# A change to a kernel

A Trainium2 kernel in Tile for eight cores. Each change is traced through the code before it is run; then its result is given, and at the end why.

## The inputs

From the reference program:

~~~python
kernel_name = 'mk_audio_tower_d1_tok_audfeat2048_r4_d5baf7'
~~~

The reference program's inputs, by name, type and shape, before any split over the cores:

~~~text
x: bfloat16 [8, 750, 320]
L0_tok_ln_pre_g: bfloat16 [640]
L0_tok_ln_pre_b: bfloat16 [640]
L0_tok_router_w: bfloat16 [8, 640]
L0_tok_router_b: bfloat16 [8]
L0_tok_shared_w12: bfloat16 [256, 640]
L0_tok_shared_w3: bfloat16 [512, 128]
L0_tok_experts_w12: bfloat16 [8, 256, 640]
L0_tok_experts_w3: bfloat16 [8, 512, 128]
L0_tok_ln_post_g: bfloat16 [512]
L0_tok_ln_post_b: bfloat16 [512]
L0_attn_Wq: bfloat16 [2048, 512]
L0_attn_bq: bfloat16 [2048]
L0_attn_Wk: bfloat16 [512, 512]
L0_attn_bk: bfloat16 [512]
L0_attn_Wv: bfloat16 [512, 512]
L0_attn_bv: bfloat16 [512]
L0_attn_Wo: bfloat16 [512, 2048]
L0_ffn_gate_w: bfloat16 [8, 512]
L0_ffn_w_gate: bfloat16 [8, 512, 352]
L0_ffn_w_up: bfloat16 [8, 512, 352]
L0_ffn_w_down: bfloat16 [8, 352, 512]
L0_ffn_shgate_w: bfloat16 [512]
L0_ffn_shw_gate: bfloat16 [512, 704]
L0_ffn_shw_up: bfloat16 [512, 704]
L0_ffn_shw_down: bfloat16 [704, 512]
~~~

## The kernel

This version passes the check below. Lines that stand in the diff are not repeated here, as marked.

~~~python
# ... lines 1 to 4 stand in the diff
F32 = mybir.dt.float32
F16 = mybir.dt.float16
ACT = mybir.ActivationFunctionType
ALU = mybir.AluOpType
AX = mybir.AxisListType
T = 375
NT = [128, 128, 119]
E = 8
HF = 352
HS = 704
CAP = 128
NS = E * CAP
LIM = 128
def input_shard_spec():
    return {"x": (("core_a", "core_b", "hbm"), None, None)}
def kernel(tc, ins, outs):
    nc = tc.nc
    out = outs[0]
    x = ins["x"]
    with tc.sbuf_pool(name="w", bufs=1) as wp, tc.sbuf_pool(name="c", bufs=1) as cp, \
            tc.sbuf_pool(name="s", bufs=2) as sp, tc.psum_pool(name="ps", bufs=1) as psp, \
            tc.tile_pool(name="dram", bufs=1, space=bass.MemoryType.DRAM) as dp:
        def bank(tag, bufs, shape, dt):
            t = psp.tile([128, 512 if dt == F32 else 1024], dt, name=tag, tag=tag, bufs=bufs)
            f = 1
            for v in shape[1:]:
                f *= v
            t = t[0:shape[0], 0:f]
            return t.rearrange("p (a b) -> p a b", a=shape[1]) if len(shape) == 3 else t
        def mm(shape, dt=F32):
            return bank("mm", 4, shape, dt)
        def acct(shape, dt=F32):
            return bank("acc", 3, shape, dt)
        def sm(shape, dt=F32):
            return bank("sm", 1, shape, dt)
        aw = tc.alloc_tile_pool(name="aw", bufs=1)
        tp = tc.alloc_tile_pool(name="tok", bufs=1)
# ... lines 42 to 73 stand in the diff
        wvT = aw.tile([128, 4, 512], BF, name="wvT")
        wqT = aw.tile([128, 4, 2048], BF, name="wqT")
        woT = aw.tile([128, 16, 512], BF, name="woT")
        wgf = wp.tile([128, 4 * E * HF + 32], BF, name="wg")
        wuf = wp.tile([128, 4 * E * HF + 32], BF, name="wu")
        nc.vector.memset(wgf[:, 4 * E * HF:], 0.0)
        nc.vector.memset(wuf[:, 4 * E * HF:], 0.0)
        wg = wgf[:, 0:4 * E * HF].rearrange("p (k e h) -> p k e h", k=4, e=E)
        wu = wuf[:, 0:4 * E * HF].rearrange("p (k e h) -> p k e h", k=4, e=E)
        swg = wp.tile([128, 4, HS], BF, name="swg")
# ... lines 84 to 94 stand in the diff
        nc.sync.dma_start_transpose(out=wvT[:], in_=ins["L0_attn_Wv"][:, :])
        nc.sync.dma_start_transpose(out=wqT[:], in_=ins["L0_attn_Wq"][:, :])
        nc.sync.dma_start_transpose(out=woT[:], in_=ins["L0_attn_Wo"][:, :])
        nc.sync.dma_start(out=swg[:], in_=ins["L0_ffn_shw_gate"].rearrange("(k p) h -> p k h", p=128))
        nc.sync.dma_start(out=swu[:], in_=ins["L0_ffn_shw_up"].rearrange("(k p) h -> p k h", p=128))
        nc.sync.dma_start(out=swd[:, 0:5, :], in_=ins["L0_ffn_shw_down"][0:640, :].rearrange("(k p) h -> p k h", p=128))
        nc.sync.dma_start(out=swd[0:64, 5, :], in_=ins["L0_ffn_shw_down"][640:704, :])
        for k in range(4):
            nc.sync.dma_start(out=wg[:, k, :, :], in_=ins["L0_ffn_w_gate"][:, k * 128:(k + 1) * 128, :].rearrange("e p h -> p e h"))
            nc.sync.dma_start(out=wu[:, k, :, :], in_=ins["L0_ffn_w_up"][:, k * 128:(k + 1) * 128, :].rearrange("e p h -> p e h"))
        def stats(src_chunks, n, eps):
            st = sp.tile([128, len(src_chunks), 6], F32, name="st", bufs=3)
            for c, a in enumerate(src_chunks):
                nc.vector.bn_stats(out=st[:n, c, :], in_=a)
# ... lines 109 to 159 stand in the diff
        nc.scalar.copy(rwT[:], p[:])
        rgb = cp.tile([128, 2, 5, 8], F32, name="rgb")
        rg = cp.tile([128, 5, 32], BF, name="rg")
        for v in range(2):
            nc.gpsimd.tensor_tensor(out=rgb[:, v], in0=rwT[:], in1=colv[:, v * 5:v * 5 + 5].unsqueeze(2).to_broadcast([128, 5, 8]), op=ALU.mult)
            nc.gpsimd.tensor_copy(rg[:, :, v * 16:v * 16 + 8], rgb[:, v])
            nc.gpsimd.tensor_tensor(out=rg[:, :, v * 16 + 8:v * 16 + 16], in0=rgb[:, v], in1=rg[:, :, v * 16:v * 16 + 8], op=ALU.subtract)
        xT = tp.tile([128, 5, 384], BF, name="xT", tag="xa")
        for k in range(5):
            p = mm([128, 384], BF)
            for i in range(3):
                nc.tensor.transpose(p[:, i * 128:(i + 1) * 128], xt[:, i, k * 128:(k + 1) * 128], idb[:])
            nc.scalar.copy(xT[:, k, :], p[:])
        pr = sm([128, 4, 32])
# ... lines 174 to 183 stand in the diff
                nc.tensor.transpose(p[:, i * 128:(i + 1) * 128], n16[:, i, k * 128:(k + 1) * 128], idh[:])
            if k % 2 == 0:
                nc.scalar.activation(out=nxT[:, k, :], in_=p[:], func=ACT.Identity, scale=colv[:, k:k + 1], bias=colv[:, 5 + k:6 + k])
# ... lines 187 to 208 stand in the diff
        nc.scalar.activation(out=ex[:], in_=ex[:], func=ACT.Exp)
        nc.vector.tensor_tensor(out=mk[:], in0=lg[:], in1=mx[:, :, 1:2].to_broadcast([128, 3, 8]), op=ALU.is_ge)
        nc.vector.tensor_reduce(out=z[:], in_=ex[:], axis=AX.X, op=ALU.add)
        nc.vector.tensor_mul(ex[:], ex[:], mk[:])
# ... lines 213 to 219 stand in the diff
            g = mm([128, T])
            u = mm([128, T])
            for k in range(5):
# ... lines 223 to 241 stand in the diff
        va = cp.tile([128, 3, 4, 130], BF, name="va")
        nc.gpsimd.memset(va[:, :, :, 128:130], 1.0)
        h = cp.tile([128, 3, 512], F32, name="h", tag="hn")
        def w3_stage(i):
            n = NT[i]
            acc = acct([128, 512])
            for q, e in enumerate(order):
                nc.tensor.matmul(acc[:n, :], lhsT=actT[:, e, i * 128:i * 128 + n], rhs=w3T[:, 0, e * 512:(e + 1) * 512],
                                 start=q == 0, stop=q == 8)
            mv, rs = stats([acc[:n, :]], n, 1e-6)
            nc.vector.scalar_tensor_tensor(out=h[:n, i, :], in0=acc[:n, :], scalar=mv[:n, 0:1], in1=pg[:n, :],
                                           op0=ALU.subtract, op1=ALU.mult)
# ... lines 254 to 260 stand in the diff
            for k in range(4):
# ... lines 262 to 279 stand in the diff
            kv_stage(i)
        tp.release()
        wdp = tc.alloc_tile_pool(name="wdp", bufs=1)
        tp2 = tc.alloc_tile_pool(name="att", bufs=1)
        wd = wdp.tile([128, E, 3, 512], BF, name="wd")
        for j in range(2):
            nc.sync.dma_start(out=wd[:, :, j, :], in_=ins["L0_ffn_w_down"][:, j * 128:(j + 1) * 128, :].rearrange("e p h -> p e h"))
        nc.sync.dma_start(out=wd[0:96, :, 2, :], in_=ins["L0_ffn_w_down"][:, 256:352, :].rearrange("e p h -> p e h"))
        attT = tp2.tile([128, 16, 384], BF, name="attT")
        sqT = tp2.tile([128, 8, T], BF, name="sqT")
        kv = cp.tile([128, 4, 130], BF, name="kv")
        def kv_group(g):
            pkv = acct([128, 130])
            for i in range(3):
                n = NT[i]
                nc.tensor.matmul(pkv[:], lhsT=sk[:n, i, g * 128:(g + 1) * 128], rhs=va[:n, i, g, :], start=i == 0, stop=i == 2)
            nc.vector.tensor_copy(kv[:, g, :], pkv[:])
        def q_head(hh):
            pq = mm([128, T])
            for k in range(4):
                nc.tensor.matmul(pq[:], lhsT=wqT[:, k, hh * 128:(hh + 1) * 128], rhs=lT[:, k, 0:T], start=k == 0, stop=k == 3)
            eq = sp.tile([128, T], BF, name="eq")
            nc.scalar.activation(out=eq[:], in_=pq[:], func=ACT.Relu, scale=-1.0, bias=nbq[:, hh:hh + 1])
            nc.scalar.activation(out=eq[:], in_=eq[:], func=ACT.Exp, scale=-1.0)
            nc.vector.scalar_tensor_tensor(out=sqT[:, hh % 8, :], in0=pq[:], scalar=bq1[:, hh:hh + 1], in1=eq[:], op0=ALU.add, op1=ALU.max)
        def att_group(g, i):
            n = NT[i]
            pn = sm([128, 4])
            for j in range(4):
                hh = g * 4 + j
                nc.tensor.matmul(pn[:n, j:j + 1], lhsT=sqT[:, hh % 8, i * 128:i * 128 + n], rhs=kv[:, g, 128:129], start=True, stop=True)
            rn = sp.tile([128, 4], F32, name="rn", bufs=3)
            nc.vector.tensor_scalar_add(rn[:n], pn[:n], 1e-6)
            nc.vector.reciprocal(rn[:n], rn[:n])
            po = acct([128, 4, 128])
            for j in range(4):
                hh = g * 4 + j
                nc.tensor.matmul(po[:n, j, :], lhsT=sqT[:, hh % 8, i * 128:i * 128 + n], rhs=kv[:, g, 0:128], start=True, stop=True)
            if n < 128:
                at = tp2.tile([128, 512], BF, name="at2", bufs=2)
                nc.gpsimd.memset(at[96:128, :], 0.0)
            else:
                at = tp2.tile([128, 512], BF, name="at", bufs=3)
            nc.vector.tensor_mul(at[:n, :].rearrange("p (j e) -> p j e", j=4), po[:n],
                                 rn[:n].unsqueeze(2).to_broadcast([n, 4, 128]))
            nc.sync.dma_start_transpose(out=attT[:, g * 4:(g + 1) * 4, i * 128:(i + 1) * 128], in_=at[:])
        for g in range(4):
            q_head(g * 4)
            q_head(g * 4 + 1)
            if g == 0:
                for gg in range(4):
                    kv_group(gg)
            else:
                att_group(g - 1, 0)
            q_head(g * 4 + 2)
            if g > 0:
                att_group(g - 1, 1)
# ... lines 337 to 372 stand in the diff
            nc.vector.tensor_sub(l2lo[:n, :], l2n[:n, :], l2[:n, i, :])
            return l2lo
        def l2_stage(i, l2lo):
            n = NT[i]
            p = mm([128, 4, 128], F16)
            for k in range(4):
                nc.tensor.transpose(p[:, k, :], l2[:, i, k * 128:(k + 1) * 128], idh[:])
            nc.scalar.copy(l2T[:, :, i * 128:(i + 1) * 128], p[:])
            p = mm([128, 4, 128], F16)
            for k in range(4):
                nc.tensor.transpose(p[:, k, :], l2lo[:, k * 128:(k + 1) * 128], idh[:])
            loT = sp.tile([128, 4, 128], F16, name="loT", bufs=2)
            nc.vector.tensor_copy(loT[:], p[:])
            pl = sm([128, 9])
            for k in range(4):
# ... lines 388 to 431 stand in the diff
            g = mm([128, t1 - t0])
            u = mm([128, t1 - t0])
            for k in range(4):
                nc.tensor.matmul(g[:m], lhsT=swg[:, k, sl], rhs=l2T[:, k, t0:t1], start=k == 0, stop=k == 3)
            for k in range(4):
                nc.tensor.matmul(u[:m], lhsT=swu[:, k, sl], rhs=l2T[:, k, t0:t1], start=k == 0, stop=k == 3)
            s = sp.tile([128, 384], BF, name="s", bufs=3)
            nc.scalar.activation(out=s[:m, 0:t1 - t0], in_=g[:m], func=ACT.Silu)
            nc.vector.tensor_mul(shT[:m, j, t0:t1], s[:m, 0:t1 - t0], u[:m])
        for j in range(6):
            shared_gu(j, 0, 256)
            if j == 2:
                l2_stage(2, lo2)
        for j in range(6):
            shared_gu(j, 256, T)
        pt = sm([128, 8])
        for j in range(3):
            nc.tensor.matmul(pt[:], lhsT=ones[:NT[j], :], rhs=msk[:NT[j], j, :], start=j == 0, stop=j == 2)
        cnt = cp.tile([128, 1], F32, name="cnt")
        cnti = cp.tile([128, 1], mybir.dt.int32, name="cnti")
        nc.vector.tensor_reduce(out=cnt[:], in_=pt[:], axis=AX.X, op=ALU.max)
        nc.vector.tensor_copy(cnti[:], cnt[:])
        def shared_down(i):
            n = NT[i]
            acc = acct([128, 512])
            for j in range(6):
# ... lines 458 to 465 stand in the diff
            for (dst, wf) in ((g, wgf), (u, wuf)):
                for j in range(3):
                    for k in range(4):
                        c = (k * E + e) * HF + j * 128
                        nc.tensor.matmul(dst[:, j * 128:(j + 1) * 128], lhsT=wf[:, c:c + 128], rhs=xgT[:, k, e * CAP:(e + 1) * CAP],
                                         start=k == 0, stop=k == 3)
            s = sp.tile([128, 384], BF, name="s", bufs=3)
            nc.scalar.activation(out=s[:], in_=g[:], func=ACT.Silu)
            a = sp.tile([128, 384], BF, name="a", bufs=3)
            nc.vector.tensor_mul(a[:], s[:], u[:])
            return a
        def expert_down(e, a):
            y = acct([128, 512])
            for j in range(3):
                m = min(128, HF - j * 128)
                nc.tensor.matmul(y[:], lhsT=a[:m, j * 128:(j + 1) * 128], rhs=wd[:m, e, j, :], start=j == 0, stop=j == 2)
            ys = sp.tile([128, 512], BF, name="ys", bufs=3)
            if e % 2 == 0:
                nc.scalar.copy(ys[:], y[:])
            else:
                nc.vector.tensor_copy(ys[:], y[:])
            nc.sync.dma_start(out=yd[e * CAP:(e + 1) * CAP, :], in_=ys[:])
        prev = None
        for e in range(E):
            a = expert_gu(e)
            if prev is not None:
                expert_down(e - 1, prev)
            prev = a
        shared_down(0)
        expert_down(E - 1, prev)
        shared_down(1)
        shared_down(2)
        for i in range(3):
            n = NT[i]
# ... lines 500 to 506 stand in the diff
            fw = sp.tile([128, 2], F32, name="fw")
            fo = sp.tile([128, 2, 8], F32, name="fo")
# ... lines 509 to 522 stand in the diff
                    m = min(128, HF - j * 128)
                    sl = slice(j * 128, j * 128 + m)
                    g = mm([128, T])
                    u = mm([128, T])
                    for k in range(4):
                        nc.tensor.matmul(g[:m], lhsT=wg[:, k, e, sl], rhs=l2T[:, k, 0:T], start=k == 0, stop=k == 3)
                    for k in range(4):
# ... lines 530 to 536 stand in the diff
                    nc.scalar.activation(out=s[:m, 0:T], in_=g[:m], func=ACT.Silu)
                    a = sp.tile([128, 384], BF, name="a", bufs=3)
                    nc.vector.tensor_mul(a[:m, 0:T], s[:m, 0:T], u[:m])
                    nc.vector.tensor_mul(a[:m, 0:T], a[:m, 0:T], cbs[:m])
                    for i in range(3):
                        n = NT[i]
                        nc.tensor.matmul(acc[i][:n, :], lhsT=a[:m, i * 128:i * 128 + n], rhs=wd[:m, e, j, :],
                                         start=e == 0 and j == 0, stop=e == E - 1 and j == 2)
            for i in range(3):
                n = NT[i]
                nc.vector.tensor_add(h2[:n, i, :], acc[i][:n, :], h2[:n, i, :])
# ... lines 548 to 565 stand in the diff
~~~

## The check

Each version is built for the chip and then run in the instruction-level simulator with its race detector on. The run must end, and the outputs must be finite and agree with the reference within bounds. A version can fail by a data race, a semaphore race, a deadlock, NaN or inf, wrong values, a read of memory that it has not written, or a refusal by the build. The simulator fills memory that was never written with NaN and refuses most reads of bytes that still belong to an earlier tile. Tile gives a tile its slot at its first write; tiles of one tag take their slots in the order in which the code first writes them, while other ready work may be reordered; a deadlock over slots is found when the kernel is built.

## Change 1, to the kernel above

~~~diff
--- before.py
+++ after.py
@@ -1,4 +1,4 @@
-from concourse import mybir
+from concourse import libnrt, mybir
 import concourse.bass as bass
 from concourse.masks import make_identity
 BF = mybir.dt.bfloat16
@@ -42,32 +42,28 @@
         idb = cp.tile([128, 128], BF, name="idb")
         make_identity(nc, idb[:])
         idh = cp.tile([128, 128], F16, name="idh")
-        nc.gpsimd.tensor_copy(idh[:], idb[:])
+        nc.vector.tensor_copy(idh[:], idb[:])
         mhalf = cp.tile([128, 1], F32, name="mhalf")
-        nc.gpsimd.memset(mhalf[:], -0.5)
+        nc.vector.memset(mhalf[:], -0.5)
         ones = cp.tile([128, 128], BF, name="ones")
         nc.vector.memset(ones[:], 1.0)
         xt = tp.tile([128, 3, 640], BF, name="xt")
-        nc.vector.memset(xt[96:128, 2, :], 0.0)
         xr = x[0].rearrange("(t two) d -> t (two d)", two=2)
         nc.sync.dma_start(out=xt[:, 0, :], in_=xr[0:128, :])
-        nc.scalar.dma_start(out=xt[:, 1, :], in_=xr[128:256, :])
+        nc.sync.dma_start(out=xt[:, 1, :], in_=xr[128:256, :])
         nc.sync.dma_start(out=xt[0:119, 2, :], in_=xr[256:375, :])
-        rows = cp.tile([26, 128], BF, name="rows")
+        nc.sync.dma_start(out=xt[119:128, 2, :], in_=xr[0:9, :])
+        rows = cp.tile([10, 128], BF, name="rows")
+        rowb = cp.tile([16, 128], BF, name="rowb")
+        rw = cp.tile([8, 640], BF, name="rw")
+        rb_bc = cp.tile([128, 8], BF, name="rb_bc")
+        gw = cp.tile([9, 512], BF, name="gw")
+        pg = cp.tile([128, 512], BF, name="pg")
+        pb = cp.tile([128, 512], BF, name="pb")
+        bkv = cp.tile([1, 1024], BF, name="bkv")
         nc.scalar.dma_start(out=rows[0:5, :], in_=ins["L0_tok_ln_pre_g"].rearrange("(k p) -> k p", p=128))
         nc.scalar.dma_start(out=rows[5:10, :], in_=ins["L0_tok_ln_pre_b"].rearrange("(k p) -> k p", p=128))
-        nc.scalar.dma_start(out=rows[10:26, :], in_=ins["L0_attn_bq"].rearrange("(k p) -> k p", p=128))
-        rw = cp.tile([8, 640], BF, name="rw")
         nc.scalar.dma_start(out=rw[:], in_=ins["L0_tok_router_w"][:, :])
-        rb_bc = cp.tile([128, 8], BF, name="rb_bc")
-        nc.scalar.dma_start(out=rb_bc[:], in_=ins["L0_tok_router_b"][:].partition_broadcast(128))
-        gw = cp.tile([9, 512], BF, name="gw")
-        nc.scalar.dma_start(out=gw[0:8, :], in_=ins["L0_ffn_gate_w"][:, :])
-        nc.scalar.dma_start(out=gw[8:9, :], in_=ins["L0_ffn_shgate_w"][:].unsqueeze(0))
-        pg = cp.tile([128, 512], BF, name="pg")
-        pb = cp.tile([128, 512], BF, name="pb")
-        bk = cp.tile([128, 512], BF, name="bk")
-        bv = cp.tile([128, 512], BF, name="bv")
         w12T = tp.tile([128, 5, 9 * 256], BF, name="w12T")
         w3T = tp.tile([128, 1, 9 * 512], BF, name="w3T")
         wkT = aw.tile([128, 4, 512], BF, name="wkT")
@@ -84,11 +80,17 @@
         swu = wp.tile([128, 4, HS], BF, name="swu")
         swd = wp.tile([128, 6, 512], BF, name="swd")
         nc.sync.dma_start_transpose(out=w12T[:, :, 2048:2304], in_=ins["L0_tok_shared_w12"][:, :])
+        nc.sync.dma_start(out=rb_bc[:], in_=ins["L0_tok_router_b"][:].partition_broadcast(128))
         w12f = ins["L0_tok_experts_w12"].rearrange("e r d -> (e r) d")
         for e in range(0, E, 2):
             nc.sync.dma_start_transpose(out=w12T[:, :, e * 256:(e + 2) * 256], in_=w12f[e * 256:(e + 2) * 256, :])
-        for t_, n_ in ((pg, "L0_tok_ln_post_g"), (pb, "L0_tok_ln_post_b"), (bk, "L0_attn_bk"), (bv, "L0_attn_bv")):
+        for t_, n_ in ((pg, "L0_tok_ln_post_g"), (pb, "L0_tok_ln_post_b")):
             nc.sync.dma_start(out=t_[:], in_=ins[n_][:].partition_broadcast(128))
+        nc.sync.dma_start(out=bkv[:, 0:512], in_=ins["L0_attn_bk"][:].unsqueeze(0))
+        nc.sync.dma_start(out=bkv[:, 512:1024], in_=ins["L0_attn_bv"][:].unsqueeze(0))
+        nc.sync.dma_start(out=rowb[:], in_=ins["L0_attn_bq"].rearrange("(k p) -> k p", p=128))
+        nc.sync.dma_start(out=gw[0:8, :], in_=ins["L0_ffn_gate_w"][:, :])
+        nc.sync.dma_start(out=gw[8:9, :], in_=ins["L0_ffn_shgate_w"][:].unsqueeze(0))
         nc.sync.dma_start_transpose(out=w3T[:, :, 4096:4608], in_=ins["L0_tok_shared_w3"][:, :])
         nc.sync.dma_start_transpose(out=w3T[:, :, 0:4096], in_=ins["L0_tok_experts_w3"].rearrange("e o h -> (e o) h"))
         nc.sync.dma_start_transpose(out=wkT[:], in_=ins["L0_attn_Wk"][:, :])
@@ -109,51 +111,48 @@
             mv = sp.tile([128, 2], F32, name="mv", bufs=3)
             nc.vector.bn_aggr(out=mv[:n, :], in_=st[:n])
             rs = sp.tile([128, 1], F32, name="rs", bufs=3)
-            nc.gpsimd.tensor_scalar_add(rs[:n], mv[:n, 1:2], eps)
+            nc.vector.tensor_scalar_add(rs[:n], mv[:n, 1:2], eps)
             nc.gpsimd.tensor_tensor(out=rs[:n], in0=rs[:n], in1=mhalf[:n], op=ALU.pow)
             return mv, rs
         def normalize(dst, src, mv, rs, n):
             nc.vector.tensor_scalar(out=dst, in0=src, scalar1=mv[:n, 0:1], scalar2=rs[:n, 0:1],
                                     op0=ALU.subtract, op1=ALU.mult)
-        colv = cp.tile([128, 26], F32, name="colv")
+        def normalize_act(dst, src, mv, rs, n):
+            nm = sp.tile([128, 1], F32, name="nm", bufs=3)
+            nc.vector.scalar_tensor_tensor(out=nm[:n], in0=mv[:n, 0:1], scalar=-1.0, in1=rs[:n], op0=ALU.mult, op1=ALU.mult)
+            nc.scalar.activation(out=dst, in_=src, func=ACT.Identity, scale=rs[:n, 0:1], bias=nm[:n, 0:1])
+        colv = cp.tile([128, 10], F32, name="colv")
         bq1 = cp.tile([128, 16], F32, name="bq1")
         nbq = cp.tile([128, 16], F32, name="nbq")
         rwT = cp.tile([128, 5, 8], BF, name="rwT")
         gwT = cp.tile([128, 4, 9], BF, name="gwT")
         nxT = tp.tile([128, 5, 384], F16, name="nxT")
         n16 = cp.tile([128, 3, 640], F16, name="n16", tag="hn")
-        combT = cp.tile([9, 2, 384], F16, name="combT")
+        combT = cp.tile([16, 384], F16, name="combT")
         ln = cp.tile([128, 3, 512], F16, name="ln")
-        sel = cp.tile([9, 9, 128], BF, name="sel")
-        nmean = cp.tile([128, 3], F32, name="nmean")
-        rstd = cp.tile([128, 3], F32, name="rstd")
+        sel = cp.tile([16, 8, 128], BF, name="sel")
         c1 = cp.tile([128, 8], F32, name="c1")
         c0 = cp.tile([128, 8], F32, name="c0")
         prs = cp.tile([128, 4, 32], F32, name="prs")
+        mvs, rss = [], []
         for i in range(3):
             mv, rs = stats([xt[:, i, 0:320], xt[:, i, 320:640]], 128, 1e-6)
             normalize(n16[:, i, :], xt[:, i, :], mv, rs, 128)
-            nc.gpsimd.tensor_scalar_mul(nmean[:, i:i + 1], mv[:, 0:1], -1.0)
-            nc.gpsimd.tensor_copy(rstd[:, i:i + 1], rs[:])
-        nc.gpsimd.memset(sel[:], 1.0)
-        nc.gpsimd.affine_select(out=sel[:], in_=sel[:], compare_op=ALU.is_equal, fill=0.0, base=0,
-                                pattern=[[-1, 9], [0, 128]], channel_multiplier=1)
-        nc.gpsimd.memset(ln[96:128, 2, :], 0.0)
+            mvs.append(mv)
+            rss.append(rs)
         tri = cp.tile([128, 128], BF, name="tri")
         nc.gpsimd.affine_select(out=tri[:], in_=ones[:], compare_op=ALU.is_gt, fill=0.0, base=0,
                                 pattern=[[1, 128]], channel_multiplier=-1)
         iota8 = cp.tile([128, 8], F32, name="iota8")
         nc.gpsimd.iota(iota8[:], pattern=[[1, 8]], base=0, channel_multiplier=0, allow_small_or_imprecise_dtypes=True)
         zt = sp.tile([128, 512], F16, name="zt", tag="l2lo", bufs=3)
-        nc.gpsimd.memset(zt[:], 0.0)
+        nc.vector.memset(zt[:], 0.0)
         xg = dp.tile([NS, 512], F16, name="xg")
         yd = dp.tile([NS, 512], BF, name="yd")
-        nc.gpsimd.dma_start(out=xg[:].rearrange("(s p) d -> p s d", p=128), in_=zt[:].unsqueeze(1).to_broadcast([128, 8, 512]))
-        p = mm([128, 26], BF)
-        nc.tensor.transpose(p[:], rows[:], idb[0:26, 0:26])
+        nc.sync.dma_start(out=xg[:].rearrange("(s p) d -> p s d", p=128), in_=zt[:].unsqueeze(1).to_broadcast([128, 8, 512]))
+        p = mm([128, 10], BF)
+        nc.tensor.transpose(p[:], rows[:], idb[0:10, 0:10])
         nc.scalar.copy(colv[:], p[:])
-        nc.gpsimd.tensor_scalar_add(bq1[:], colv[:, 10:26], 1.0)
-        nc.gpsimd.tensor_scalar_mul(nbq[:], colv[:, 10:26], -1.0)
         p = mm([128, 5, 8], BF)
         for k in range(5):
             nc.tensor.transpose(p[:, k, :], rw[:, k * 128:(k + 1) * 128], idb[0:8, 0:8])
@@ -174,10 +173,6 @@
         for i in range(4):
             for k in range(5):
                 nc.tensor.matmul(pr[:, i, :], lhsT=xT[:, k, i * 128:(i + 1) * 128] if i < 3 else ones[:], rhs=rg[:, k, :], start=k == 0, stop=k == 4)
-        p = mm([128, 4, 10], BF)
-        for k in range(4):
-            nc.tensor.transpose(p[:, k, 0:9], gw[:, k * 128:(k + 1) * 128], idb[0:9, 0:9])
-        nc.scalar.copy(gwT[:], p[:, :, 0:9])
         for k in range(5):
             p = acct([128, 384], F16)
             for i in range(3):
@@ -187,22 +182,21 @@
             else:
                 nc.vector.tensor_scalar(out=nxT[:, k, :], in0=p[:], scalar1=colv[:, k:k + 1], scalar2=colv[:, 5 + k:6 + k],
                                         op0=ALU.mult, op1=ALU.add)
-        lgm = cp.tile([128, 3, 8], F32, name="lgm")
         lg = cp.tile([128, 3, 8], F32, name="lg")
         mx = cp.tile([128, 3, 8], F32, name="mx")
         ex = cp.tile([128, 3, 8], F32, name="ex")
         mk = cp.tile([128, 3, 8], F32, name="mk")
         z = cp.tile([128, 3], F32, name="z")
         d = cp.tile([128, 3], F32, name="d")
-        comb = cp.tile([128, 3, 8], F16, name="comb")
+        comb = cp.tile([128, 3, 16], F16, name="comb")
         nc.vector.tensor_copy(prs[:], pr[:])
         nc.vector.tensor_add(lg[:], prs[:, 0:3, 0:8], prs[:, 0:3, 8:16])
-        nc.vector.tensor_add(c1[:], prs[:, 3, 0:8], prs[:, 3, 8:16])
+        nc.vector.scalar_tensor_tensor(out=c1[:], in0=prs[:, 3, 0:8], scalar=-1.0, in1=prs[:, 3, 8:16], op0=ALU.mult, op1=ALU.subtract)
         nc.vector.tensor_add(c0[:], prs[:, 3, 16:24], prs[:, 3, 24:32])
         nc.vector.tensor_add(c0[:], c0[:], rb_bc[:])
         for i in range(3):
-            nc.vector.scalar_tensor_tensor(out=lg[:, i, :], in0=c1[:], scalar=nmean[:, i:i + 1], in1=lg[:, i, :], op0=ALU.mult, op1=ALU.add)
-            nc.vector.scalar_tensor_tensor(out=lg[:, i, :], in0=lg[:, i, :], scalar=rstd[:, i:i + 1], in1=c0[:], op0=ALU.mult, op1=ALU.add)
+            nc.vector.scalar_tensor_tensor(out=lg[:, i, :], in0=c1[:], scalar=mvs[i][:, 0:1], in1=lg[:, i, :], op0=ALU.mult, op1=ALU.add)
+            nc.vector.scalar_tensor_tensor(out=lg[:, i, :], in0=lg[:, i, :], scalar=rss[i][:, 0:1], in1=c0[:], op0=ALU.mult, op1=ALU.add)
         for i in range(3):
             nc.vector.max(out=mx[:, i, :], in_=lg[:, i, :])
         nc.vector.tensor_sub(ex[:], lg[:], mx[:, :, 0:1].to_broadcast([128, 3, 8]))
@@ -213,7 +207,11 @@
         nc.vector.tensor_reduce(out=d[:], in_=ex[:], axis=AX.X, op=ALU.add)
         nc.vector.scalar_tensor_tensor(out=d[:], in0=z[:], scalar=1e-20, in1=d[:], op0=ALU.mult, op1=ALU.add)
         nc.vector.reciprocal(d[:], d[:])
-        nc.vector.tensor_mul(comb[:], ex[:], d[:].unsqueeze(2).to_broadcast([128, 3, 8]))
+        nc.vector.tensor_mul(ex[:], ex[:], d[:].unsqueeze(2).to_broadcast([128, 3, 8]))
+        nc.vector.tensor_copy(comb[:, :, 0:8], ex[:])
+        nc.vector.tensor_sub(comb[:, :, 8:16], ex[:], comb[:, :, 0:8])
+        nc.scalar.copy(sel[:], idb[0:16, 0:8].unsqueeze(2).to_broadcast([16, 8, 128]))
+        nc.vector.tensor_add(sel[:], sel[:], idb[0:16, 8:16].unsqueeze(2).to_broadcast([16, 8, 128]))
         actT = tp.tile([128, 9, 384], F16, name="actT", tag="xa")
         order = [8] + list(range(8))
         for q, e in enumerate(order):
@@ -223,19 +221,30 @@
                 nc.tensor.matmul(g[:], lhsT=w12T[:, k, e * 256:e * 256 + 128], rhs=nxT[:, k, 0:T], start=k == 0, stop=k == 4)
             for k in range(5):
                 nc.tensor.matmul(u[:], lhsT=w12T[:, k, e * 256 + 128:e * 256 + 256], rhs=nxT[:, k, 0:T], start=k == 0, stop=k == 4)
+            if q == 4:
+                p = sm([128, 16], BF)
+                nc.tensor.transpose(p[:], rowb[:], idb[0:16, 0:16])
+                nc.vector.tensor_scalar_add(bq1[:], p[:], 1.0)
+                nc.vector.tensor_scalar_mul(nbq[:], p[:], -1.0)
+            if q == 5:
+                p = sm([128, 4, 10], BF)
+                for k in range(4):
+                    nc.tensor.transpose(p[:, k, 0:9], gw[:, k * 128:(k + 1) * 128], idb[0:9, 0:9])
+                nc.vector.tensor_copy(gwT[:], p[:, :, 0:9])
             if q == 1:
-                pc = sm([8, 384], F16)
+                pc = sm([16, 384], F16)
                 for i in range(3):
                     nc.tensor.transpose(pc[:, i * 128:(i + 1) * 128], comb[:, i, :], idh[:])
-                nc.vector.tensor_copy(combT[0:8, 0, :], pc[:])
-            s = sp.tile([128, T], F16, name="st_", bufs=3)
+                nc.vector.tensor_copy(combT[:], pc[:])
+            s = sp.tile([128, T], F32, name="st_", bufs=2)
             nc.scalar.activation(out=s[:], in_=g[:], func=ACT.Silu)
             if e < 8:
                 cb = acct([128, T])
-                nc.tensor.matmul(cb[:], lhsT=sel[0:8, e, :], rhs=combT[0:8, 0, 0:T], start=True, stop=True)
+                nc.tensor.matmul(cb[:], lhsT=sel[:, e, :], rhs=combT[:, 0:T], start=True, stop=True)
                 nc.vector.tensor_mul(s[:], s[:], cb[:])
             nc.vector.tensor_mul(actT[:, e, 0:T], s[:], u[:])
         tiles = list(range(3))
+        nc.gpsimd.memset(ln[96:128, 2, :], 0.0)
         lT = cp.tile([128, 4, 384], F16, name="lT")
         sk = cp.tile([128, 3, 512], BF, name="sk")
         nc.gpsimd.memset(sk[96:128, 2, :], 0.0)
@@ -254,7 +263,7 @@
             nc.vector.scalar_tensor_tensor(out=h[:n, i, :], in0=h[:n, i, :], scalar=rs[:n, 0:1], in1=pb[:n, :],
                                            op0=ALU.mult, op1=ALU.add)
             mv, rs = stats([h[:n, i, :]], n, 1e-5)
-            normalize(ln[:n, i, :], h[:n, i, :], mv, rs, n)
+            normalize_act(ln[:n, i, :], h[:n, i, :], mv, rs, n)
         def kv_stage(i):
             n = NT[i]
             p = mm([128, 4, 128], F16)
@@ -262,18 +271,16 @@
                 nc.tensor.transpose(p[:, k, :], ln[:, i, k * 128:(k + 1) * 128], idh[:])
             nc.scalar.copy(lT[:, :, i * 128:(i + 1) * 128], p[:])
             pk = mm([128, 512])
-            for k in range(4):
-                nc.tensor.matmul(pk[:n, :], lhsT=lT[:, k, i * 128:i * 128 + n], rhs=wkT[:, k, :], start=k == 0, stop=k == 3)
             pv = mm([128, 512])
-            for k in range(4):
-                nc.tensor.matmul(pv[:n, :], lhsT=lT[:, k, i * 128:i * 128 + n], rhs=wvT[:, k, :], start=k == 0, stop=k == 3)
-            kp = sp.tile([128, 512], F32, name="kp")
-            nc.vector.tensor_add(kp[:n], pk[:n], bk[:n])
+            for c, (pp, wt) in enumerate(((pk, wkT), (pv, wvT))):
+                nc.tensor.matmul(pp[:n, :], lhsT=ones[0:1, 0:n], rhs=bkv[:, c * 512:(c + 1) * 512], start=True, stop=False)
+                for k in range(4):
+                    nc.tensor.matmul(pp[:n, :], lhsT=lT[:, k, i * 128:i * 128 + n], rhs=wt[:, k, :], start=False, stop=k == 3)
             ek = sp.tile([128, 512], BF, name="ek")
-            nc.scalar.activation(out=ek[:n], in_=kp[:n], func=ACT.Relu, scale=-1.0)
+            nc.scalar.activation(out=ek[:n], in_=pk[:n], func=ACT.Relu, scale=-1.0)
             nc.scalar.activation(out=ek[:n], in_=ek[:n], func=ACT.Exp, scale=-1.0)
-            nc.vector.tensor_add(va[:n, i, :, 0:128], pv[:n].rearrange("p (g e) -> p g e", g=4), bv[:n].rearrange("p (g e) -> p g e", g=4))
-            nc.vector.scalar_tensor_tensor(out=sk[:n, i, :], in0=kp[:n], scalar=1.0, in1=ek[:n], op0=ALU.add, op1=ALU.max)
+            nc.vector.scalar_tensor_tensor(out=sk[:n, i, :], in0=pk[:n], scalar=1.0, in1=ek[:n], op0=ALU.add, op1=ALU.max)
+            nc.scalar.copy(va[:n, i, :, 0:128], pv[:n].rearrange("p (g e) -> p g e", g=4))
         for i in tiles:
             w3_stage(i)
         for i in tiles:
@@ -337,36 +344,39 @@
             q_head(g * 4 + 3)
             if g > 0:
                 att_group(g - 1, 2)
-        for i in range(3):
-            att_group(3, i)
         h2 = h
         l2 = ln
         l2T = lT
-        hl = cp.tile([128, 3, 8], F32, name="hl")
         hm = cp.tile([128, 3, 8], F32, name="hm")
+        scat = []
+        base8 = cp.tile([1, 8], BF, name="base8")
+        nc.gpsimd.tensor_scalar_mul(base8[:], iota8[0:1, :], float(CAP))
+        lim8 = cp.tile([128, 8], F32, name="lim8")
+        nc.gpsimd.tensor_scalar(out=lim8[:], in0=iota8[:], scalar1=float(CAP), scalar2=float(LIM), op0=ALU.mult, op1=ALU.add)
+        ok2 = cp.tile([128, 3, 2], F32, name="ok2")
+        wk = cp.tile([128, 3, 2], F32, name="wk")
+        slotg = cp.tile([128, 3, 2], mybir.dt.uint32, name="slotg")
         hi8 = cp.tile([128, 3, 8], mybir.dt.uint32, name="hi8")
-        hif = cp.tile([128, 3, 2], F32, name="hif")
         oh = cp.tile([128, 3, 2, 8], F32, name="oh")
         msk = cp.tile([128, 3, 8], BF, name="msk")
         th = cp.tile([128, 3, 2], F32, name="th")
         tw = cp.tile([128, 3, 2], F32, name="tw")
         wts = cp.tile([128, 3, 3], F32, name="wts")
         op = cp.tile([128, 3, 2, 8], F32, name="op")
-        pk2 = cp.tile([128, 3, 2], F32, name="pk2")
-        ov = cp.tile([128, 3, 2], F32, name="ov")
+        ov = cp.tile([128, 3, 8], F32, name="ov")
         sl2 = cp.tile([128, 3, 2], F32, name="sl2")
         slot = cp.tile([128, 3, 2], mybir.dt.uint32, name="slot")
-        nc.gpsimd.memset(slot[:], 0)
-        def wo_stage(i):
-            n = NT[i]
-            pw = acct([128, 512])
-            for hh in range(16):
+        def wo_part(pw, i, h0, h1):
+            n = NT[i]
+            for hh in range(h0, h1):
                 nc.tensor.matmul(pw[:n], lhsT=attT[:, hh, i * 128:i * 128 + n], rhs=woT[:, hh, :], start=hh == 0, stop=hh == 15)
+        def wo_post(pw, i):
+            n = NT[i]
             nc.vector.tensor_add(h2[:n, i, :], pw[:n], h[:n, i, :])
             mv, rs = stats([h2[:n, i, :]], n, 1e-5)
+            normalize(l2[:n, i, :], h2[:n, i, :], mv, rs, n)
             l2n = sp.tile([128, 512], F32, name="kp")
-            normalize(l2n[:n, :], h2[:n, i, :], mv, rs, n)
-            nc.scalar.copy(l2[:n, i, :], l2n[:n, :])
+            normalize_act(l2n[:n, :], h2[:n, i, :], mv, rs, n)
             l2lo = sp.tile([128, 512], F16, name="l2lo", tag="l2lo", bufs=3)
             if n < 128:
                 nc.gpsimd.memset(l2lo[96:128, :], 0.0)
@@ -388,44 +398,54 @@
                 nc.tensor.matmul(pl[:], lhsT=l2T[:, k, i * 128:(i + 1) * 128], rhs=gwT[:, k, :], start=k == 0, stop=False)
             for k in range(4):
                 nc.tensor.matmul(pl[:], lhsT=loT[:, k, :], rhs=gwT[:, k, :], start=False, stop=k == 3)
-            nc.vector.tensor_copy(hl[:, i, :], pl[:, 0:8])
-            nc.vector.max(out=hm[:, i, :], in_=hl[:, i, :])
-            nc.vector.max_index(out=hi8[:, i, :], in_max=hm[:, i, :], in_values=hl[:, i, :])
-            nc.vector.tensor_copy(hif[:, i, :], hi8[:, i, 0:2])
+            nc.vector.max(out=hm[:, i, :], in_=pl[:, 0:8])
+            nc.vector.max_index(out=hi8[:, i, :], in_max=hm[:, i, :], in_values=pl[:, 0:8])
+            nc.scalar.activation(out=tw[:, i, 1:2], in_=pl[:, 8:9], func=ACT.Tanh, scale=0.5)
             nc.vector.tensor_tensor(out=oh[:, i], in0=iota8[:].unsqueeze(1).to_broadcast([128, 2, 8]),
-                                    in1=hif[:, i, :].unsqueeze(2).to_broadcast([128, 2, 8]), op=ALU.is_equal)
+                                    in1=hi8[:, i, 0:2].unsqueeze(2).to_broadcast([128, 2, 8]), op=ALU.is_equal)
             nc.vector.tensor_add(msk[:, i, :], oh[:, i, 0, :], oh[:, i, 1, :])
+            pp = sm([128, 8])
+            nc.tensor.matmul(pp[:], lhsT=ones[0:1, :], rhs=base8[0:1, :], start=True, stop=False)
+            for j in range(i):
+                nc.tensor.matmul(pp[:], lhsT=ones[:], rhs=msk[:, j, :], start=False, stop=False)
+            nc.tensor.matmul(pp[:], lhsT=tri[:n, :], rhs=msk[:n, i, :], start=False, stop=True)
+            nc.vector.tensor_tensor(out=ov[:, i, :], in0=pp[:], in1=lim8[:], op=ALU.is_ge)
+            nc.vector.scalar_tensor_tensor(out=ov[:, i, :], in0=ov[:, i, :], scalar=4096.0, in1=pp[:], op0=ALU.mult, op1=ALU.add)
+            nc.vector.tensor_tensor(out=op[:, i], in0=oh[:, i], in1=ov[:, i, :].unsqueeze(1).to_broadcast([128, 2, 8]), op=ALU.mult)
+            nc.vector.tensor_reduce(out=sl2[:, i, :], in_=op[:, i], axis=AX.X, op=ALU.add)
+            nc.vector.tensor_copy(slot[:, i, :], sl2[:, i, :])
+            for k in range(2):
+                scat.append(nc.gpsimd.indirect_dma_start(
+                    out=xg[:], out_offset=bass.IndirectOffsetOnAxis(ap=slot[:n, i, k:k + 1], axis=0),
+                    in_=l2[:n, i, :], in_offset=None, bounds_check=NS - 1, oob_is_err=False))
             nc.vector.tensor_sub(th[:, i, 0:1], hm[:, i, 0:1], hm[:, i, 1:2])
-            nc.vector.tensor_copy(th[:, i, 1:2], pl[:, 8:9])
-            nc.scalar.activation(out=tw[:, i, :], in_=th[:, i, :], func=ACT.Tanh, scale=0.5)
+            nc.scalar.activation(out=tw[:, i, 0:1], in_=th[:, i, 0:1], func=ACT.Tanh, scale=0.5)
             nc.gpsimd.tensor_scalar(out=wts[:, i, 0:1], in0=tw[:, i, 0:1], scalar1=0.5, scalar2=0.5, op0=ALU.mult, op1=ALU.add)
             nc.gpsimd.tensor_scalar(out=wts[:, i, 1:2], in0=tw[:, i, 0:1], scalar1=-0.5, scalar2=0.5, op0=ALU.mult, op1=ALU.add)
             nc.gpsimd.tensor_scalar(out=wts[:, i, 2:3], in0=tw[:, i, 1:2], scalar1=0.5, scalar2=0.5, op0=ALU.mult, op1=ALU.add)
-            pp = sm([128, 8])
-            for j in range(i):
-                nc.tensor.matmul(pp[:], lhsT=ones[:], rhs=msk[:, j, :], start=j == 0, stop=False)
-            nc.tensor.matmul(pp[:], lhsT=tri[:n, :], rhs=msk[:n, i, :], start=i == 0, stop=True)
-            nc.vector.tensor_tensor(out=op[:, i], in0=oh[:, i], in1=pp[:].unsqueeze(1).to_broadcast([128, 2, 8]), op=ALU.mult)
-            nc.vector.tensor_reduce(out=pk2[:, i, :], in_=op[:, i], axis=AX.X, op=ALU.add)
-            nc.vector.scalar_tensor_tensor(out=sl2[:, i, :], in0=hif[:, i, :], scalar=float(CAP), in1=pk2[:, i, :], op0=ALU.mult, op1=ALU.add)
-            nc.vector.tensor_scalar(out=ov[:, i, :], in0=pk2[:, i, :], scalar1=float(LIM), scalar2=4096.0, op0=ALU.is_ge, op1=ALU.mult)
-            nc.vector.tensor_add(slot[:, i, :], sl2[:, i, :], ov[:, i, :])
-            for k in range(2):
-                ins_ = nc.gpsimd.indirect_dma_start(
-                    out=xg[:], out_offset=bass.IndirectOffsetOnAxis(ap=slot[:n, i, k:k + 1], axis=0),
-                    in_=l2[:n, i, :], in_offset=None, bounds_check=NS - 1, oob_is_err=False)
-                tc.add_to_no_dep_group("scatter", ins_.ins)
-        lo0 = wo_stage(0)
-        lo1 = wo_stage(1)
+            nc.gpsimd.tensor_scalar(out=ok2[:, i, :], in0=sl2[:, i, :], scalar1=4096.0, scalar2=None, op0=ALU.is_lt)
+            nc.gpsimd.tensor_tensor(out=wk[:, i, :], in0=wts[:, i, 0:2], in1=ok2[:, i, :], op=ALU.mult)
+            nc.gpsimd.tensor_scalar(out=slotg[:, i, :], in0=sl2[:, i, :], scalar1=float(NS - 1), scalar2=None, op0=ALU.min)
+        pw = [mm([128, 512]) for i in range(3)]
+        wo_part(pw[0], 0, 0, 8)
+        for i in range(3):
+            att_group(3, i)
+        wo_part(pw[0], 0, 8, 12)
+        wo_part(pw[1], 1, 0, 12)
+        wo_part(pw[0], 0, 12, 16)
+        lo0 = wo_post(pw[0], 0)
+        wo_part(pw[1], 1, 12, 16)
+        lo1 = wo_post(pw[1], 1)
+        wo_part(pw[2], 2, 0, 8)
         l2_stage(0, lo0)
-        lo2 = wo_stage(2)
+        wo_part(pw[2], 2, 8, 16)
+        lo2 = wo_post(pw[2], 2)
         l2_stage(1, lo1)
         tp2.release()
         f2 = tc.alloc_tile_pool(name="ffn", bufs=1)
         shT = f2.tile([128, 6, 384], BF, name="shT")
         xgT = f2.tile([128, 4, NS], F16, name="xgT")
         yg = f2.tile([128, 6, 512], BF, name="yg")
-        nc.gpsimd.memset(yg[:], 0.0)
         def shared_gu(j, t0, t1):
             m = min(128, HS - j * 128)
             sl = slice(j * 128, j * 128 + m)
@@ -458,8 +478,13 @@
                 m = min(128, HS - j * 128)
                 nc.tensor.matmul(acc[:n, :], lhsT=shT[:m, j, i * 128:i * 128 + n], rhs=swd[:m, j, :], start=j == 0, stop=j == 5)
             nc.vector.scalar_tensor_tensor(out=h2[:n, i, :], in0=acc[:n, :], scalar=wts[:n, i, 2:3], in1=h2[:n, i, :], op0=ALU.mult, op1=ALU.add)
+        for a_ in range(6):
+            for b_ in range(a_):
+                tc.declare_no_dep(scat[a_].ins, scat[b_].ins, reason="every token has a slot of its own")
         for e in range(0, E, 2):
-            nc.sync.dma_start_transpose(out=xgT[:, :, e * CAP:(e + 2) * CAP], in_=xg[e * CAP:(e + 2) * CAP, :])
+            ld = nc.sync.dma_start_transpose(out=xgT[:, :, e * CAP:(e + 2) * CAP], in_=xg[e * CAP:(e + 2) * CAP, :])
+            for a_ in range(6):
+                tc.add_manual_dep(ld.ins, scat[a_].ins.name, mybir.DependencyInfo(mybir.DependencyClass.Sync, mybir.DependencyReason.DATA), reason="gathered rows")
         def expert_gu(e):
             g = mm([128, 384])
             u = mm([128, 384])
@@ -500,7 +525,7 @@
             for k in range(2):
                 nc.gpsimd.indirect_dma_start(
                     out=yg[:n, i * 2 + k, :], out_offset=None, in_=yd[:],
-                    in_offset=bass.IndirectOffsetOnAxis(ap=slot[:n, i, k:k + 1], axis=0), bounds_check=NS - 1, oob_is_err=False)
+                    in_offset=bass.IndirectOffsetOnAxis(ap=slotg[:n, i, k:k + 1], axis=0), bounds_check=NS - 1, oob_is_err=False)
         over = nc.values_load(cnti[0:1, 0:1], min_val=0, max_val=T)
         with tc.If(over > LIM):
             fc = sp.tile([128, 3, 8], F16, name="fc", bufs=1)
@@ -509,14 +534,14 @@
             nc.vector.memset(fc[96:128, 2, :], 0.0)
             for i in range(3):
                 n = NT[i]
-                nc.vector.tensor_scalar(out=fw[:n], in0=pk2[:n, i, :], scalar1=float(LIM), scalar2=None, op0=ALU.is_ge)
+                nc.vector.tensor_scalar(out=fw[:n], in0=sl2[:n, i, :], scalar1=4096.0, scalar2=None, op0=ALU.is_ge)
                 nc.vector.tensor_mul(fw[:n], fw[:n], wts[:n, i, 0:2])
                 nc.vector.tensor_tensor(out=fo[:n], in0=oh[:n, i], in1=fw[:n].unsqueeze(2).to_broadcast([n, 2, 8]), op=ALU.mult)
                 nc.vector.tensor_add(fc[:n, i, :], fo[:n, 0, :], fo[:n, 1, :])
             pc = sm([8, 384], F16)
             for i in range(3):
                 nc.tensor.transpose(pc[:, i * 128:(i + 1) * 128], fc[:, i, :], idh[:])
-            nc.vector.tensor_copy(combT[0:8, 1, :], pc[:])
+            nc.vector.tensor_copy(combT[0:8, :], pc[:])
             acc = [acct([128, 512]) for i in range(3)]
             for e in range(E):
                 for j in range(3):
@@ -530,7 +555,7 @@
                         nc.tensor.matmul(u[:m], lhsT=wu[:, k, e, sl], rhs=l2T[:, k, 0:T], start=k == 0, stop=k == 3)
                     if j == 0:
                         cb = sm([128, T])
-                        nc.tensor.matmul(cb[:], lhsT=sel[0:8, e, :], rhs=combT[0:8, 1, 0:T], start=True, stop=True)
+                        nc.tensor.matmul(cb[:], lhsT=sel[0:8, e, :], rhs=combT[0:8, 0:T], start=True, stop=True)
                         cbs = sp.tile([128, T], BF, name="cbs")
                         nc.scalar.copy(cbs[:], cb[:])
                     s = sp.tile([128, 384], BF, name="s", bufs=3)
@@ -548,18 +573,33 @@
         mine = sk
         for i in range(3):
             n = NT[i]
-            nc.vector.scalar_tensor_tensor(out=h2[:n, i, :], in0=yg[:n, i * 2, :], scalar=wts[:n, i, 0:1], in1=h2[:n, i, :], op0=ALU.mult, op1=ALU.add)
-            nc.vector.scalar_tensor_tensor(out=mine[:n, i, :], in0=yg[:n, i * 2 + 1, :], scalar=wts[:n, i, 1:2], in1=h2[:n, i, :], op0=ALU.mult, op1=ALU.add)
+            nc.vector.scalar_tensor_tensor(out=h2[:n, i, :], in0=yg[:n, i * 2, :], scalar=wk[:n, i, 0:1], in1=h2[:n, i, :], op0=ALU.mult, op1=ALU.add)
+            nc.vector.scalar_tensor_tensor(out=mine[:n, i, :], in0=yg[:n, i * 2 + 1, :], scalar=wk[:n, i, 1:2], in1=h2[:n, i, :], op0=ALU.mult, op1=ALU.add)
         f2.release()
         wdp.release()
         aw.release()
         f3 = tc.alloc_tile_pool(name="fin", bufs=1)
         every = [f3.tile([128, 8, 512], BF, name=f"every{i}") for i in range(3)]
-        for i in range(3):
-            n = NT[i]
-            with tc.collective(replica_groups=[list(range(8))], shared_outs=[every[i][:]], sems=1) as cc:
-                (recv,) = cc.sems
-                inc = cc.remote_dma_broadcast_einops(every[i][:], mine[:, i, :], remote_sem=recv, repeat="R p f -> S p R f")
-                cc.wait_inc(recv, inc, acquire=[every[i][:]])
-            nc.sync.dma_start(out=out[:, i * 128:i * 128 + n, :].rearrange("b t d -> t b d"), in_=every[i][:n, :, :])
+        inv = {libnrt.physical_to_logical_core_id(p, 0): p for p in range(128)}
+        every_aps = [t[:] for t in every]
+        for i in range(3):
+            n = NT[i]
+            nc.sync.dma_start(out=out[0, i * 128:i * 128 + n, :], in_=mine[:n, i, :])
+        with tc.collective(replica_groups=[list(range(8))], shared_outs=every_aps, sems=3) as cc:
+            for arm in tc.SwitchCoreId([mybir.EngineType.Pool], n=128):
+                r = arm.logical % 8
+                root = inv[arm.logical - r]
+                to = libnrt.PhysicalAddress.from_phys(root)
+                for i in range(3):
+                    if r > 0:
+                        cc.remote_dma(every[i][:, r, :], mine[:, i, :], remote_sem=cc.sems[i], pid=to.pnc, routing_id=to.rid,
+                                      dma_engine_mask=libnrt.get_dma_mask_from_physical(arm.pa.phys, root))
+                if r == 0:
+                    cc.wait_entry_barrier(synchronizes=every_aps)
+                    for i in range(3):
+                        inc = sum(bin(libnrt.get_dma_mask_from_physical(inv[arm.logical + v], root)).count("1") for v in range(1, 8))
+                        cc.wait_inc(cc.sems[i], inc, acquire=[every[i][:]])
+        for i in range(3):
+            n = NT[i]
+            nc.sync.dma_start(out=out[1:8, i * 128:i * 128 + n, :].rearrange("b t d -> t b d"), in_=every[i][:n, 1:8, :])
         f3.release()
~~~

### Trace

1. The hunks, in the diff's order.
- The import gains `libnrt`; `idh`, `mhalf`, `zt` move to the vector engine, and the zero fill of `xg` moves to the sync queue.
- `xt[119:128, 2, :]` is filled from `xr[0:9]`; `rows` splits into `rows` and `rowb`; `bk`, `bv` become the row `bkv`.
- `normalize_act` is added; `mvs`, `rss` replace `nmean`, `rstd`.
- `comb` carries 16 columns and `combT` 16 rows (high, low), `sel` is 16 by 8 by 128, and `st_` is F32 with 2 slots.
- Transposes for `bq1`, `nbq` and `gwT` move to q 4 and 5, under tag `sm`.
- K and V biases enter by a one-row matmul.
- The Wo projection is split over three `mm` tiles.
- Slots come from `pp` with `base8` and `lim8`; `slotg`, `wk` serve the gather, and the memsets of `slot` and `yg` go.
- Scatter ordering becomes `declare_no_dep` plus `add_manual_dep`.
- The broadcast becomes sends to a root core.

2. `xt`: 119 rows come from `xr[256:375]` and rows 119 to 127 from `xr[0:9]`. All 128 rows have a writer before `stats(..., 128, ...)`. The extra columns of `nxT` are dropped by `0:T`. The removed memset leaves nothing unwritten.

3. Do the held statistics exhaust their slots? Tags `mv` and `rs` have 3 slots, and the loop holds three of each. The fourth is written in `w3_stage(0)`, after the router reads `mvs[i]` and `rss[i]`. Those reads do not depend on `w3_stage`, so no cycle exists. The sign also agrees: `c1` is minus the two parts, times the mean, against `nmean` times plus `c1` before.

4. `sel`: row p, expert e is `idb[p, e] + idb[p, 8 + e]`, so rows e and e+8 hold one. The matmul with `combT` adds high and low parts. At q 1 the transpose of `comb[:, i, :]` gives 16 by 128, and `combT` is written before `cb` for e = 0. In the overflow branch `sel[0:8]` selects only row e, and `combT[0:8, :]` is rewritten there. Values match.

5. Tag `sm` has one slot. Its first writers in program order are `pr`, `pc` at q 1, `rowb`'s tile at q 4, `gw`'s at q 5, then `pn`. Each is read before the next one is written. `gwT` pieces are 9 wide at a stride of 10 in BF16. The Trainium skill's PSUM page says that a 2-byte transpose writes pairs and a lone last slot is paired with zero; that zero falls on column 9, which is not read. Starts 0, 10, 20, 30 are even, so the words are aligned.

6. In `l2_stage`, is `pl` overwritten by `pp` while still needed? `max`, `max_index` and the Tanh read `pl` before `pp = sm([128, 8])`, and nothing reads it afterwards. Old reads through `hl` and `th[:, i, 1:2]` are gone. Each vector instruction has at most one PSUM tensor input: `pp[:]` goes with `ov` or `lim8` in SBUF. GpSimd reads only SBUF here.

7. Slot numbers. `base8` is 0, 128, ..., 896, exact in BF16. The one-row matmul starts the group with `start=True`, earlier `msk` blocks add, and `tri` adds the earlier tokens of the block. For expert 3 with rank 5, `pp` is 389 and `lim8` is 512, so `slot` is 389. With rank 128, `pp` is 512, `ov` becomes 4608, and the bound 1023 drops the scatter. `slotg` is then 1023, a written `yd` row, and `wk` is 0. Without the `yg` memset, rows `:n` are all gathered. Padding rows are never offsets.

8. The `pk` group opens with `ones[0:1, 0:n]` times `bkv`, `start=True`, then four matmuls with `start=False`, the last stopping. `pk` and `pv` are separate banks, so neither clears the other's bits. `va[:, :, :, 128:130]` keeps its ones.

9. Wo split. Heads 0 to 7 of tile 0 need attention groups 0 and 1, which precede. Heads 8 to 11 need group 2, done inside the loop at g = 3; heads 12 to 15 need group 3, traced just before. `pw[0]`, `pw[1]`, `pw[2]` take three of four `mm` slots. At `l2_stage(0)` the two transposing tiles use the fourth, then freed slots, since both `wo_post` calls precede. `att_group` uses `sm` and `acct` only. No slot cycle appears.

10. `l2` is now rounded from the vector result and `l2n` from the activation engine. Since `l2lo` is `l2n - l2`, their sum still restores `l2n` for the gate.

11. Scatters. The six writes of `xg` get their mutual edges dropped; tokens own distinct slots, so no bytes are shared. Do they still follow the zero fill? Each writes `xg[:]` after it in the trace, and all issue from the Pool queue, where the first one's wait precedes the later ones. Are the loads ordered after all six? The `add_manual_dep` loop names every scatter with class `Sync` for each of the four loads. The Trainium skill's DMA page requires the full completion count, not queue order; a `Sync` edge carries that wait.

12. Space: `bkv` at 2048 bytes balances the removed `bk` and `bv`; `st_` grows 750 bytes while `combT` and `sel` shrink about 1000. Growth is small.

13. The collective. Root r = 0 receives `every[i][:, r, :]` for r 1 to 7 and waits on `cc.sems[i]`, one semaphore per tile, so tile 0's arrivals cannot meet tile 1's wait. The count sums the mask bits of the same seven source-to-root pairs that the senders use. `mine` rows 119 to 127 of tile 2 keep `sk`'s memset, so whole-tile sends read written bytes. The root has no send and calls `wait_entry_barrier` itself.

14. Do cores 1 to 7 read unwritten data? They run `out[1:8, ...]` from `every[i][:n, 1:8, :]`, which no send fills there. `shared_outs=every_aps` declares the tiles as the collective's outputs, and only the root's output is complete by design: `out[0]` comes from the local `mine`. How the check treats the other cores' outputs is not printed. On the root, columns 1 to 7 all have a sender and column 0 is not read.

15. Weighing: arithmetic, slots and orders close. The riskiest new access is the final read of `every`, closed on the root by `cc.wait_inc(cc.sems[i], inc, acquire=[every[i][:]])` and left open only for the non-root cores. A pass is forecast, with an unwritten read there as the leading alternative.

Verdict before the run: it passes the check (chance of passing: 66 in 100).

### Result

The version read memory that it had not written, or went out of bounds.

~~~text
concourse.bass_interp.WorkerFailure: Worker process crashed during simulation: 8 (exit code 1)
Worker 8 raised RuntimeError: Attempt to read data for sbuf tensor every0_2366 (id: 284) accessed memory that's potentially conflicting with
- wkT_143 (line 69, id: 21)
- wvT_144 (line 70, id: 22)
~~~

## Why change 1 failed

Another version passed the same check. Against the failing version:

~~~diff
--- before.py
+++ after.py
@@ -39,6 +39,7 @@
             return bank("sm", 1, shape, dt)
         aw = tc.alloc_tile_pool(name="aw", bufs=1)
         tp = tc.alloc_tile_pool(name="tok", bufs=1)
+        pid = nc.partition_id()
         idb = cp.tile([128, 128], BF, name="idb")
         make_identity(nc, idb[:])
         idh = cp.tile([128, 128], F16, name="idh")
@@ -599,7 +600,8 @@
                     for i in range(3):
                         inc = sum(bin(libnrt.get_dma_mask_from_physical(inv[arm.logical + v], root)).count("1") for v in range(1, 8))
                         cc.wait_inc(cc.sems[i], inc, acquire=[every[i][:]])
-        for i in range(3):
-            n = NT[i]
-            nc.sync.dma_start(out=out[1:8, i * 128:i * 128 + n, :].rearrange("b t d -> t b d"), in_=every[i][:n, 1:8, :])
+        with tc.If(pid == 0):
+            for i in range(3):
+                n = NT[i]
+                nc.sync.dma_start(out=out[1:8, i * 128:i * 128 + n, :].rearrange("b t d -> t b d"), in_=every[i][:n, 1:8, :])
         f3.release()
~~~

The message stops a read of `every0_2366` because the bytes still belong to `wkT_143` and `wvT_144`. Those two tiles came from pool `aw`, and `aw.release()` runs just before `f3.release()`'s pool "fin" is allocated, so "fin" reuses their space. The read is `in_=every[i][:n, 1:8, :]`, traced on every core.

Only one core gets bytes there. The sends `cc.remote_dma(every[i][:, r, :], ...)` all go to `root`, and `cc.wait_inc(cc.sems[i], inc, acquire=[every[i][:]])`, which executes nothing itself and makes later reads of `every[i]` wait for the count, is announced under `if r == 0:`. After the join the reads on the other cores wait for the same count, to which the join pads them, but padding brings no bytes. On a core with r from 1 to 7 nothing writes `every[0]`, so the final DMA reads the old weight bytes. The rule that refuses this is the stated check: a read of bytes that still belong to an earlier tile. The message names worker 8 and no arm, but the repair leaves the root's read in place and passes, so the refused read is that of a non-root core.

The repair's `pid = nc.partition_id()` and `with tc.If(pid == 0):` keep the read on the core with pid 0, which is a cure: the stale read is no longer executed elsewhere. On a chip the other cores would copy stale weight bytes into their own `out[1:8]`. Whether anything uses those copies is not printed.

The trace in hindsight. Step 14 reached the exact place and asked the right question: cores 1 to 7 run `out[1:8, ...]` "from `every[i][:n, 1:8, :]`, which no send fills there". It then let the question go with "only the root's output is complete by design" and "How the check treats the other cores' outputs is not printed". The check is printed: a version fails by a read of memory that it has not written, and the simulator refuses most reads of bytes that still belong to an earlier tile. That applies to the read itself, whatever is later compared. The printed `aw.release()` before `f3` showed whose bytes might lie underneath.

`shared_outs=every_aps` was taken as a declaration of the outputs; it writes nothing.

Step 15 closed the read "on the root" and forecast a pass, though a read by seven cores is certain on every schedule. Step 13's "The root has no send" is right. Step 12's 750 bytes for `st_` is right too: three F16 slots of 375 are 2250 bytes and two F32 slots 3000, before any padding. Step 13's "waits on `cc.sems[i]`" is loose: the call holds no engine, and later reads and writes of the acquired tiles wait for the count.

To carry over. When a broadcast to all cores becomes a send to one root and nothing else writes the receive buffer on the other cores, check that every later read of the receive buffer is confined to the core that receives; a read traced on all cores then meets unwritten or reused bytes on the others.
